# A change to a kernel

A Trainium2 kernel in raw Bass. Each change is traced through the code before it is run; then its result is given, and at the end why.

## The inputs

The reference program's inputs, by name, type and shape:

~~~text
x: float32 [1, 2048, 256]
ctx_1024: float32 [1, 1601, 256]
mask_BxSxS2_ik0: int32 [1, 2048, 1601]
g_xattn: float32 [2]
g_ffn: float32 [2]
L0_xattn_wq: float32 [256, 256]
L0_xattn_bq: float32 [256]
L0_xattn_wk: float32 [256, 256]
L0_xattn_bk: float32 [256]
L0_xattn_wv: float32 [256, 256]
L0_xattn_bv: float32 [256]
L0_xattn_wo: float32 [256, 256]
L0_xattn_bo: float32 [256]
L0_ffn_w1s: float32 [256, 1024]
L0_ffn_w2s: float32 [256, 1024]
L0_ffn_w3s: float32 [1024, 256]
L0_ffn_W1: float32 [8, 256, 1024]
L0_ffn_W2: float32 [8, 256, 1024]
L0_ffn_W3: float32 [8, 1024, 256]
L0_ffn_Wg: float32 [256, 8]
L1_xattn_wq: float32 [256, 256]
L1_xattn_bq: float32 [256]
L1_xattn_wk: float32 [256, 256]
L1_xattn_bk: float32 [256]
L1_xattn_wv: float32 [256, 256]
L1_xattn_bv: float32 [256]
L1_xattn_wo: float32 [256, 256]
L1_xattn_bo: float32 [256]
L1_ffn_W_gate_router: float32 [256, 8]
L1_ffn_expert_bias: float32 [8]
L1_ffn_Wg: float32 [8, 256, 192]
L1_ffn_Wu: float32 [8, 256, 192]
L1_ffn_Wd: float32 [8, 192, 256]
L1_ffn_Wg_s: float32 [256, 192]
L1_ffn_Wu_s: float32 [256, 192]
L1_ffn_Wd_s: float32 [192, 256]
~~~

## The kernel

This version passes the check below. Parts that the changes do not touch are left out, as marked.

~~~python
from contextlib import ExitStack
import concourse.bass as bass
from concourse import mybir
F32 = mybir.dt.float32
BF16 = mybir.dt.bfloat16
I32 = mybir.dt.int32
ALU = mybir.AluOpType
ACT = mybir.ActivationFunctionType
AX = mybir.AxisListType
P = 128
T = 2048
D = 256
S = 1601
H = 16
DK = D // H
DB = D // P
QT = T // P
KT = -(-S // P)
CH = 512
NC = T // CH
HALF = 1024
PART = 3
# ... lines 23 to 32 stand in the diff
def keys_of(kt):
    return min(P, S - kt * P)
def wait(eng, sem, value, apart=False):
    if isinstance(value, int):
        if value > 0:
            eng.wait_ge(sem, value)
    else:
        eng.wait_ge(sem, value)
        if apart:
            eng.nop(nofuse=True)
class Scope:
    used = []
    def __init__(self, nc, ctx, stage):
        self.nc, self.ctx, self.stage = nc, ctx, stage
    def sb(self, name, shape, dt):
        return self.ctx.enter_context(self.nc.sbuf_tensor(f"{self.stage}_{name}", shape, dt))
    def ps(self, name, shape, dt):
        return self.ctx.enter_context(self.nc.psum_tensor(f"{self.stage}_{name}", shape, dt))
    def sem(self, name):
        made = self.ctx.enter_context(self.nc.semaphore(f"{self.stage}_{name}"))
        Scope.used.append(made.num)
        return made
def clear_semaphores(nc):
    numbers = sorted(set(Scope.used))
    Scope.used.clear()
    runs = []
    for n in numbers:
        if runs and runs[-1][1] == n:
            runs[-1][1] = n + 1
        else:
            runs.append([n, n + 1])
    with nc.Block() as block:
        @block.gpsimd
        def _(pool):
            for first, end in runs:
                pool.sem_clear(range(first, end))
def make_constants(nc, io, const):
    with ExitStack() as ctx:
        sc = Scope(nc, ctx, "const")
        filled, made, gates_in, gated = sc.sem("filled"), sc.sem("made"), sc.sem("gates_in"), sc.sem("gated")
        raw = sc.sb("raw_gates", [P, 4], F32)
        block = ctx.enter_context(nc.Block())
        @block.gpsimd
        def _(pool):
            pool.memset(const["ident"][:, :], 0.0).then_inc(filled, 1)
            pool.memset(const["ident_bf"][:, :], 0.0).then_inc(filled, 1)
            for n, m in enumerate((const["ident"], const["ident_bf"])):
                pool.wait_ge(filled, n + 1)
                pool.affine_select(out=m[:, :], in_=m[:, :], compare_op=ALU.not_equal, fill=1.0, base=0,
                                   pattern=[[-1, P]], channel_multiplier=1).then_inc(made, 1)
            pool.memset(const["ones"][:, :], 1.0).then_inc(filled, 1)
            pool.memset(const["earlier"][:, :], 1.0).then_inc(filled, 1)
            pool.wait_ge(filled, 4)
            pool.affine_select(out=const["earlier"][:, :], in_=const["earlier"][:, :], compare_op=ALU.is_gt, fill=0.0,
                               base=0, pattern=[[1, P]], channel_multiplier=-1).then_inc(made, 1)
            pool.wait_ge(made, 3)
            for n in range(const["number"].shape[1]):
                pool.memset(const["number"][:, n:n + 1], float(n)).then_inc(made, 1)
        @block.sync
        def _(sp):
            for n, g in enumerate(("g_xattn", "g_ffn")):
                sp.dma_start(raw[:, 2 * n:2 * n + 2],
                             io[g].rearrange("(a n) -> a n", a=1).broadcast_to([P, 2])).then_inc(gates_in, 16)
        @block.scalar
        def _(act):
            act.wait_ge(gates_in, 32)
            act.activation(const["gates"][:, :], raw[:, :], ACT.Tanh).then_inc(gated, 1)
def prepare_context(nc, io, const, scratch):
    with ExitStack() as ctx:
        sc = Scope(nc, ctx, "ctx")
# ... lines 103 to 119 left out
        turned, copied = sc.sem("turned"), sc.sem("copied")
# ... lines 121 to 125 left out
        block = ctx.enter_context(nc.Block())
        KCH = PIECES
        @block.gpsimd
        def _(pool):
            pool.memset(zeros[:, :, :], 0.0).then_inc(zeroed, 1)
        @block.sync
        def _(sp):
# ... lines 133 to 144 left out
            for l in range(2):
                for part in range(PART):
                    sp.wait_ge(split, 5 * l + (1, 3, 5)[part])
                    for b in range(DB):
                        sp.dma_start(scratch["k"][l, part, b * P:(b + 1) * P, :], k_part[:, part, b]).then_inc(stored, 16)
            sp.wait_ge(v_added, KT)
            for l in range(2):
                sp.dma_start(scratch["v"][l, 0:(KT - 1) * P, :].rearrange("(t p) d -> p t d", p=P),
                             v_out[:, 0:KT - 1, l]).then_inc(stored, 16)
                sp.dma_start(scratch["v"][l, (KT - 1) * P:S, :], v_out[0:keys_of(KT - 1), KT - 1, l]).then_inc(stored, 16)
# ... lines 155 to 159 left out
        def _(pe):
            pe.wait_ge(w_in, 16 * NW)
            for n in range(NW):
                if n >= 2:
                    pe.wait_ge(copied, n - 1)
# ... lines 165 to 168 left out
                last.then_inc(turned, 1)
            pe.wait_ge(b_in, 64)
            last = pe.transpose(bank[2][:, 0:4 * DB], b_nat[:, :], const["ident"][0:4 * DB, 0:4 * DB]).then_inc(turned, 1)
            pe.wait_ge(c_in, 32)
            for kt in range(KT):
                if kt >= 2:
                    pe.wait_ge(c_copied, kt - 1)
                kn = keys_of(kt)
# ... lines 177 to 180 left out
            pe.wait_ge(copied, NW + 1)
            pe.wait_ge(c_copied, KT)
            for n, (l, b, c) in enumerate(k_tiles()):
                if n >= 2:
                    pe.wait_ge(k_copied, n - 1)
                k0, kn = KCH[c]
# ... lines 187 to 190 left out
            for kt in range(KT):
                if kt >= 2:
                    pe.wait_ge(v_added, kt - 1)
                kn = keys_of(kt)
# ... lines 195 to 199 left out
        def _(act):
            act.dma_start(c_nat[:, 0:KT - 1], io["ctx_1024"][0, 0:(KT - 1) * P, :].rearrange("(t p) d -> p t d", p=P))\
                .then_inc(c_in, 16)
            act.dma_start(c_nat[0:keys_of(KT - 1), KT - 1], io["ctx_1024"][0, (KT - 1) * P:S, :]).then_inc(c_in, 16)
            for l in range(2):
                for dst, name in ((bv[:, l], f"L{l}_xattn_bv"), (const["bo"][:, l], f"L{l}_xattn_bo")):
                    act.dma_start(dst, io[name].rearrange("(a n) -> a n", a=1).broadcast_to([P, D])).then_inc(bv_in, 16)
            for n in range(NW):
                l, w = divmod(n, 4)
                dst = (const["wq_t"][:, l], wk_t[:, l], wv_t[:, :, l], const["wo_t"][:, l])[w]
                act.wait_ge(turned, n + 1)
                act.activation(dst, bank[n % 2][:, :].rearrange("p (b d) -> p b d", b=DB), ACT.Copy).then_inc(copied, 1)
            act.wait_ge(turned, NW + 1)
            act.activation(const["bqk"][:, :], bank[2][:, 0:4 * DB], ACT.Copy).then_inc(copied, 1)
            act.wait_ge(copied, NW + 1)
            for n, (l, b, c) in enumerate(k_tiles()):
                k0, kn = KCH[c]
# ... lines 217 to 222 left out
        def _(dve):
            for kt in range(KT):
                kn = keys_of(kt)
# ... lines 226 to 237 left out
            for kt in range(KT):
                kn = keys_of(kt)
                dve.wait_ge(v_ready, kt + 1)
                dve.tensor_tensor(v_out[0:kn, kt].rearrange("p l d -> p (l d)"), bank[6 + kt % 2][0:kn, :],
                                  bv[0:kn].rearrange("p l d -> p (l d)"), ALU.add).then_inc(v_added, 1)
def split_parts(dve, full, rest, parts, split, base):
    dve.tensor_copy(parts[0], full).then_inc(split, 1)
    dve.wait_ge(split, base + 1)
    dve.tensor_tensor(rest, full, parts[0], ALU.subtract).then_inc(split, 1)
    dve.wait_ge(split, base + 2)
    dve.tensor_copy(parts[1], rest).then_inc(split, 1)
    dve.wait_ge(split, base + 3)
# ... lines 250 to 284 stand in the diff
        @block.scalar
        def _(act):
# ... lines 287 to 293 stand in the diff
        sc = Scope(nc, ctx, stage)
        LD = 4
        x_in = sc.sb("x_in", [P, QT, D], F32)
        stats = sc.sb("stats", [P, QT, 6], F32)
        mv = sc.sb("mv", [P, QT, 2], F32)
        var = sc.sb("var", [P, QT], F32)
        std = sc.sb("std", [P, QT], F32)
        inv = sc.sb("inv", [P, QT], F32)
        bank = [sc.ps(f"bank{n}", [P, CH], F32) for n in range(4)]
        landed = [sc.sem(f"landed{n}") for n in range(LD)]
        counted, spread, stable, rooted, inverted = (sc.sem(n) for n in ("counted", "spread", "stable", "rooted", "inverted"))
        scaled, turned = sc.sem("scaled"), sc.sem("turned")
        copied = [sc.sem("copied_dve"), sc.sem("copied_act")]
        block = ctx.enter_context(nc.Block())
# ... lines 308 to 310 left out
        def _(sp):
            for n in range(LD):
                sp.dma_start(x_in[:, n * per:(n + 1) * per], x_tiles[:, n * per:(n + 1) * per]).then_inc(landed[n], 16)
        def copy_out(n, copy, eng):
            eng.wait_ge(turned, n + 1)
            copy(x_nt[:, :, 2 * n * P:2 * (n + 1) * P].rearrange("p b (t q) -> p t b q", t=2),
                 bank[n % 4][:, :].rearrange("p (t b q) -> p t b q", t=2, b=DB)).then_inc(copied[n % 2], 1)
        @block.vector
        def _(dve):
            for t in range(QT):
                if t % per == 0:
                    dve.wait_ge(landed[t // per], 16)
                dve.bn_stats(stats[:, t], x_in[:, t]).then_inc(counted, 1)
            for t in range(QT):
                dve.wait_ge(counted, t + 1)
                dve.bn_aggr(mv[:, t], stats[:, t]).then_inc(spread, 1)
            dve.wait_ge(spread, QT)
            dve.tensor_scalar(var[:, :], mv[:, :, 1], 1e-5, None, ALU.add).then_inc(stable, 1)
            dve.wait_ge(rooted, 1)
            dve.reciprocal(inv[:, :], std[:, :]).then_inc(inverted, 1)
            dve.wait_ge(inverted, 1)
            for t in range(QT):
                dve.tensor_scalar(x_n[:, t], x_in[:, t], mv[:, t, 0:1], inv[:, t:t + 1], ALU.subtract, ALU.mult)\
                    .then_inc(scaled, 1)
            for n in range(0, QT // 2, 2):
                copy_out(n, dve.tensor_copy, dve)
        @block.scalar
        def _(act):
            act.wait_ge(stable, 1)
            act.activation(std[:, :], var[:, :], ACT.Sqrt).then_inc(rooted, 1)
            for n in range(1, QT // 2, 2):
                copy_out(n, lambda o, i: act.activation(o, i, ACT.Copy), act)
        @block.tensor
        def _(pe):
            for n in range(QT // 2):
                if n >= 4:
                    pe.wait_ge(copied[n % 2], (n - 4) // 2 + 1)
                for t in (2 * n, 2 * n + 1):
                    pe.wait_ge(scaled, t + 1)
                    for b in range(DB):
                        last = pe.transpose(bank[n % 4][:, ((t % 2) * DB + b) * P:((t % 2) * DB + b + 1) * P],
                                            x_n[:, t, b * P:(b + 1) * P], const["ident"][:, :])
                last.then_inc(turned, 1)
def project_queries(nc, const, scratch, l, x_nt):
    with ExitStack() as ctx:
        sc = Scope(nc, ctx, f"q{l}")
        full = sc.sb("full", [P, DB, T], F32)
        rest = sc.sb("rest", [P, DB, T], F32)
        part = sc.sb("part", [P, PART, DB, T], BF16)
        bank = [sc.ps(f"bank{n}", [P, CH], F32) for n in range(4)]
        ready, added, split, stored = sc.sem("ready"), sc.sem("added"), sc.sem("split"), sc.sem("stored")
        block = ctx.enter_context(nc.Block())
# ... lines 363 to 365 left out
        def _(pe):
            for n, (b, c) in enumerate(tiles):
                if n >= 4:
                    pe.wait_ge(added, n - 3)
                for db in range(DB):
                    last = pe.matmul(bank[n % 4][:, :], const["wq_t"][:, l, db, b * P:(b + 1) * P],
                                     x_nt[:, db, c * CH:(c + 1) * CH], start=(db == 0), stop=(db == DB - 1))
                last.then_inc(ready, 1)
        @block.vector
        def _(dve):
            for n, (b, c) in enumerate(tiles):
                dve.wait_ge(ready, n + 1)
                dve.tensor_scalar(full[:, b, c * CH:(c + 1) * CH], bank[n % 4][:, :],
                                  const["bqk"][:, 2 * l * DB + b:2 * l * DB + b + 1], scale, ALU.add, ALU.mult)\
                    .then_inc(added, 1)
            for b in range(DB):
                dve.wait_ge(added, NC * (b + 1))
                split_parts(dve, full[:, b], rest[:, b], [part[:, n, b] for n in range(PART)], split, 5 * b)
        @block.sync
        def _(sp):
            for b in range(DB):
                for n in range(PART):
# ... lines 388 to 404 stand in the diff
        inv_sum = sc.sb("inv_sum", [P, RING, NC, NC], F32)
        s_bank = [sc.ps(f"s_bank{n}", [P, HALF], F32) for n in range(2)]
        p_bank = [sc.ps(f"p_bank{n}", [P, CH], F32) for n in range(RING)]
        o_bank = sc.ps("o_bank", [P, CH], F32)
        stack_in = [sc.sem(f"stack_in{n}") for n in range(RING)]
        values_in = sc.sem("values_in")
        tail_zero = sc.sem("tail_zero")
        fixed = sc.sem("fixed")
        v_ready = sc.sem("v_ready")
# ... lines 414 to 423 left out
        block = ctx.enter_context(nc.Block())
        LOADS = 9
        GROUPS_K = [(0, 3), (3, 2), (5, 1)]
        GROUPS_Q = [(0, 0), (1, 0), (2, 0), (3, 1), (4, 1), (5, 2)]
        PER = QT * NP
        cuts = [PER * s // KT for s in range(KT + 1)]
        ENTRIES = PER + 2
        assert ENTRIES % RING == 0
        def entries(mx, tail, fresh):
# ... lines 433 to 439 stand in the diff
        def entries_before(i):
            if isinstance(i, int) and i < 2:
                return PER * i
            return i * ENTRIES - 3 if not isinstance(i, int) or i <= H else H * ENTRIES - 1
        def ring_of(i, n):
            return ((entries_before(i) if isinstance(i, int) else 0) + n) % RING
        def bank_of(i, n):
            return p_bank[ring_of(i, n)]
        def iterations(eng, body):
# ... lines 449 to 457 left out
        def score_step(i, slot, s, tail, fresh):
            if s < LATE:
                return (i - 2, (slot - 2) % RING, KT - LATE + s) if tail else None
            return (i - 1, (slot - 1) % RING, s - LATE) if fresh and s < KT else None
        def pv_step(i, slot, s, tail, fresh):
            if s <= LATE:
                return (i - 2, (slot - 2) % RING, KT - LATE + s - 1) if tail else None
            return (i - 1, (slot - 1) % RING, s - 1 - LATE) if fresh else None
        @block.sync
        def _(sp):
# ... lines 468 to 481 stand in the diff
                    prev = (slot - 1) % RING
                    for n in range(PART):
                        sp.dma_start(q_st[ROWS + n:ROWS + n + 1, prev].rearrange("a (t q) -> a t q", q=P),
                                     m_part[:, prev, n, :]).then_inc(max_in, 16)
                if not isinstance(i, int) or i + 1 < H:
                    if tail:
                        wait(sp, score_ready, (i - 1) * (2 * KT), apart=True)
                    load(i + 1, (slot + 1) % RING)
            def loop_body(i, slot, mx, tail, fresh):
                body(i, slot, mx, tail, fresh)
            for i in range(4):
                body(i, i % RING, True, i >= 2, i >= 1)
            with sp.Fori(4, H - RING, RING) as j:
                for u in range(RING):
                    body(j + u, (4 + u) % RING, True, True, True)
            for i in range(H - RING, H + 1):
                body(i, i % RING, True, True, True)
        @block.gpsimd
        def _(pool):
            pool.memset(values[:, KT - 1], 0.0).then_inc(tail_zero, 1)
            pool.wait_ge(tail_zero, 1)
            pool.memset(k_st[ROWS:AUG, :, :], 1.0).then_inc(fixed, 1)
# ... lines 504 to 510 stand in the diff
                    if not isinstance(i, int) or i >= RING:
                        wait(pool, pv_done, (i - 2) * KT, apart=True)
                    pool.tensor_copy(v_st[:, slot, :, 0:DK], values[:, :, bass.ds(i * DK, DK)]).then_inc(v_ready, 1)
            iterations(pool, body)
        @block.tensor
        def _(pe):
            pe.wait_ge(fixed, 3)
            def entry(i, slot, what, n):
                wait(pe, entry_done, entries_before(i) + (n - RING + 1))
                bank = bank_of(i, n)
# ... lines 521 to 528 left out
                else:
                    t, c = divmod(what, NP)
                    k0, kn = PIECES[c]
# ... lines 532 to 534 left out
            def scores(h, hs, kt, half):
                kn = keys_of(kt)
                if not isinstance(h, int) or 2 * (KT * h + kt) + half >= 2:
                    wait(pe, exp_done, h * (2 * KT) + (2 * kt + half - 1))
# ... lines 539 to 547 left out
            def times_values(h, hs, kt):
                kn = keys_of(kt)
# ... lines 550 to 553 left out
                wait(pe, exp_done, h * (2 * KT) + (2 * kt + 2))
# ... lines 555 to 559 left out
            def body(i, slot, mx, tail, fresh):
                if mx:
                    wait(pe, stack_in[slot], (i - slot) * (16 * LOADS // RING) + 16 * LOADS)
                listed, _ = entries(mx, tail, fresh)
                for s in range(KT):
                    now, before = score_step(i, slot, s, tail, fresh), pv_step(i, slot, s, tail, fresh)
# ... lines 566 to 583 left out
        def _(act):
            def body(i, slot, mx, tail, fresh):
                sums_at = number_of_sums(not isinstance(i, int) or i <= H, True, True)
                for s in range(KT):
                    now = score_step(i, slot, s, tail, fresh)
                    if now:
                        h, hs, kt = now
                        kn = keys_of(kt)
                        if not isinstance(h, int) or KT * h + kt >= RING:
                            wait(act, pv_done, h * KT + (kt - 2))
                        for half in range(2):
# ... lines 595 to 601 stand in the diff
                        act.activation(o_sb[:, :], o_bank[:, :], ACT.Copy).then_inc(o_copied, 1)
            iterations(act, body)
        @block.vector
        def _(dve):
            def piece(i, slot, what, n):
                t, c = divmod(what, NP)
                k0, kn = PIECES[c]
                dst = piece_max[:, slot, t, c:c + 1]
                wait(dve, entry_ready, entries_before(i) + (n + 1), apart=masked)
                if masked:
# ... lines 612 to 614 left out
                else:
                    dve.tensor_reduce(dst, bank_of(i, n)[:, 0:kn], AX.X, ALU.max).then_inc(entry_done, 1)
            def split_max(i, prev, n):
                wait(dve, entry_ready, entries_before(i) + (n + 1))
                turned = bank_of(i, n)[0:QT, 0:P]
                dve.tensor_scalar(m_part[:, prev, 0], turned, -1.0, None, ALU.mult).then_inc(max_split, 1)
                wait(dve, max_split, (i - 1) * 3 + 1)
                dve.scalar_tensor_tensor(out=m_rest[:, :], in0=turned, scalar=-1.0, in1=m_part[:, prev, 0],
                                         op0=ALU.mult, op1=ALU.subtract).then_inc(max_split, 1)
# ... lines 624 to 628 left out
            def norm(i, slot, n):
                wait(dve, entry_ready, entries_before(i) + (n + 1))
                sums = bank_of(i, n)[:, :].rearrange("p (b c v) -> p b c v", b=NC, v=VW)
                dve.reciprocal(inv_sum[:, slot], sums[:, :, :, DK]).then_inc(inverted, 1)
                wait(dve, inverted, i - 1, apart=True)
                out = attn[:, :, bass.ds((i - 2) * DK, DK)].rearrange("p (c b) d -> p b c d", b=NC)
                dve.tensor_tensor(out, sums[:, :, :, 0:DK], inv_sum[:, slot].unsqueeze(3).to_broadcast([P, NC, NC, DK]),
                                  ALU.mult).then_inc(entry_done, 1)
            def body(i, slot, mx, tail, fresh):
                listed, many = entries(mx, tail, fresh)
                for step in listed:
                    for what, n in step:
                        if what == "maxima":
                            split_max(i, (slot - 1) % RING, n)
                        elif what == "sums":
                            norm(i, slot, n)
                        else:
                            piece(i, slot, what, n)
                if mx:
# ... lines 648 to 653 stand in the diff
        x_in = sc.sb("x_in", [P, QT, D], F32)
        a_t = sc.sb("a_t", [P, DB, T], F32)
        biased = sc.sb("biased", [P, 2, D], F32)
        x_out = sc.sb("x_out", [P, QT, D], F32)
        lost = sc.sb("lost", [P, 3, QT], F32)
        t_bank = [sc.ps(f"t_bank{n}", [P, CH], F32) for n in range(4)]
        y_bank = [sc.ps(f"y_bank{n}", [P, D], F32) for n in range(4)]
        landed, marked, turned = sc.sem("landed"), sc.sem("marked"), sc.sem("turned")
        copied = sc.sem("copied")
        ready, with_bias, added, stored = sc.sem("ready"), sc.sem("with_bias"), sc.sem("added"), sc.sem("stored")
        block = ctx.enter_context(nc.Block())
        last_head = (H - 1) % RING
        @block.sync
        def _(sp):
            sp.dma_start(x_in[:, :, :], x_src.rearrange("(t p) d -> p t d", p=P)).then_inc(landed, 16)
            for n in range(4):
                sp.wait_ge(added, 4 * (n + 1))
                sp.dma_start(x_dst.rearrange("(t p) d -> p t d", p=P)[:, 4 * n:4 * n + 4],
                             x_out[:, 4 * n:4 * n + 4]).then_inc(stored, 16)
            sp.wait_ge(stored, 64)
        @block.tensor
        def _(pe):
            def turn(n):
                if n >= 4:
                    pe.wait_ge(copied, n - 3)
# ... lines 679 to 682 left out
                last.then_inc(turned, 1)
            turn(0)
            for n in range(QT // 2):
                if n + 1 < QT // 2:
                    turn(n + 1)
                pe.wait_ge(copied, n + 1)
# ... lines 689 to 696 left out
        def _(act):
            for n in range(QT // 2):
                act.wait_ge(turned, n + 1)
                act.activation(a_t[:, :, 2 * n * P:2 * (n + 1) * P].rearrange("p b (t q) -> p t b q", t=2),
                               t_bank[n % 4][:, :].rearrange("p (t b q) -> p t b q", t=2, b=DB), ACT.Copy)\
                    .then_inc(copied, 1)
        @block.vector
        def _(dve):
            if l == 0:
# ... lines 706 to 708 left out
                dve.tensor_scalar(lost[:, 1], lost[:, 0], 3.0e38, None, ALU.mult).then_inc(marked, 1)
# ... lines 710 to 714 left out
            dve.wait_ge(landed, 16)
            for t in range(QT):
                dve.wait_ge(ready, t + 1)
                dve.scalar_tensor_tensor(out=biased[:, t % 2], in0=y_bank[t % 4][:, :], scalar=lost[:, 2, t:t + 1],
                                         in1=const["bo"][:, l], op0=ALU.add, op1=ALU.add).then_inc(with_bias, 1)
                dve.wait_ge(with_bias, t + 1)
                dve.scalar_tensor_tensor(out=x_out[:, t], in0=biased[:, t % 2], scalar=const["gates"][:, l:l + 1],
                                         in1=x_in[:, t], op0=ALU.mult, op1=ALU.add).then_inc(added, 1)
class Moe:
    def __init__(self, l):
        self.l = l
        self.F, self.FW = (1024, 128) if l == 0 else (192, 96)
        self.FT = self.F // self.FW
        self.HW = min(CH, self.F)
        self.HV = self.F // self.HW
        self.K = l + 1
        self.NS = (self.K * T + E * (P - 1)) // P
        self.pre = f"L{l}_ffn_"
        self.up = [("w1s", "W1"), ("w2s", "W2")] if l == 0 else [("Wg_s", "Wg"), ("Wu_s", "Wu")]
        self.down = ("w3s", "W3") if l == 0 else ("Wd_s", "Wd")
        self.router = "Wg" if l == 0 else "W_gate_router"
        self.func = ACT.Gelu if l == 0 else ACT.Silu
def route_and_share(nc, io, const, scratch, m, x_nt, x_n, acc, place, weight, slot_expert):
    l, F, FW, FT, NS, K = m.l, m.F, m.FW, m.FT, m.NS, m.K
    with ExitStack() as ctx:
        sc = Scope(nc, ctx, f"share{l}")
# ... lines 741 to 750 left out
        sums = sc.sb("sums", [P, 2, QT, E], F32)
        total = sc.sb("total", [P, QT, E], F32)
# ... lines 753 to 755 left out
        ends = sc.sb("ends", [P, 2, E], F32)
# ... lines 757 to 776 left out
        block = ctx.enter_context(nc.Block())
        tiles = [(c, f) for c in range(NC) for f in range(FT)]
        @block.sync
        def _(sp):
            sp.dma_start(w_rt[:, :, :], io[m.pre + m.router].rearrange("(b p) e -> p b e", p=P)).then_inc(router_in, 16)
            if l == 1:
                sp.dma_start(bias[:, :], io[m.pre + "expert_bias"].rearrange("(a n) -> a n", a=1).broadcast_to([P, E]))\
                    .then_inc(router_in, 16)
            for n in range(2):
                sp.dma_start(w_up[:, n], io[m.pre + m.up[n][0]].rearrange("(b p) f -> p b f", p=P)).then_inc(w_in, 16)
            sp.dma_start(w_dn[:, :, :], io[m.pre + m.down[0]].rearrange("(b p) f -> p b f", p=FW)).then_inc(w_in, 16)
        @block.gpsimd
        def _(pool):
            pool.wait_ge(placed, K)
            for k in range(K):
                for t in range(QT):
                    pool.indirect_dma_start(scratch["sorted"][l][:, :],
                                            bass.IndirectOffsetOnAxis(ap=place[:, k, t:t + 1], axis=0),
                                            x_n[:, t], None).then_inc(scattered, 16)
            pool.wait_ge(scattered, 16 * K * QT)
# ... lines 797 to 831 left out
        def _(act):
            act.wait_ge(logits_ready, 1)
            act.activation(scores[:, :, :], r_bank[:, :, :], ACT.Copy if l == 0 else ACT.Sigmoid).then_inc(logits_act, 1)
            for n, (c, f) in enumerate(tiles):
                act.wait_ge(gate_up[0], n + 1)
                if n >= 2:
                    act.wait_ge(hid_ready, n - 1)
                act.activation(g_act[:, n % 2], a_bank[n % 2][0:FW, :], m.func).then_inc(activated, 1)
        @block.vector
        def _(dve):
# ... lines 842 to 877 left out
            def place_tokens():
                dve.wait_ge(ranked, 1)
                then(dve.tensor_copy(total[:, :, :], c_bank[:, 1]))
                src, now = total[:, :, :], 0
                d = 1
                while d < QT:
# ... lines 884 to 886 left out
                    src, now, d = dst, 1 - now, 2 * d
# ... lines 888 to 926 left out
def run_slots(nc, io, const, scratch, m, slot_expert):
# ... lines 928 to 930 left out
    with ExitStack() as ctx:
        sc = Scope(nc, ctx, f"slots{l}")
# ... lines 933 to 955 left out
        block = ctx.enter_context(nc.Block())
        assert NS % 2 == 1
        first = lambda s, n=1: isinstance(s, int) and s < n
# ... lines 959 to 1133 left out
def collect(nc, const, scratch, m, acc, place, weight, x_src, x_dst):
    l, K = m.l, m.K
    with ExitStack() as ctx:
        sc = Scope(nc, ctx, f"collect{l}")
        back = sc.sb("back", [P, K, QT, D], F32)
        x_in = sc.sb("x_in", [P, QT, D], F32)
        x_landed, summed, final, stored = sc.sem("x_landed"), sc.sem("summed"), sc.sem("final"), sc.sem("stored")
        gathered = const["gathered"][l]
        block = ctx.enter_context(nc.Block())
        @block.gpsimd
        def _(pool):
            for t in range(QT):
                for k in range(K):
                    pool.indirect_dma_start(back[:, k, t], None, scratch["back"][l][:, :],
                                            bass.IndirectOffsetOnAxis(ap=place[:, k, t:t + 1], axis=0))\
                        .then_inc(gathered[t], 16)
            for t in range(QT):
                pool.wait_ge(gathered[t], 16 * K)
        @block.sync
        def _(sp):
            sp.dma_start(x_in[:, :, :], x_src.rearrange("(t p) d -> p t d", p=P)).then_inc(x_landed, 16)
            for n in range(4):
                sp.wait_ge(final, 4 * (n + 1))
                sp.dma_start(x_dst.rearrange("(t p) d -> p t d", p=P)[:, 4 * n:4 * n + 4],
                             acc[:, 4 * n:4 * n + 4]).then_inc(stored, 16)
            sp.wait_ge(stored, 64)
        @block.vector
        def _(dve):
            dve.wait_ge(x_landed, 16)
            for t in range(QT):
                dve.wait_ge(gathered[t], 16 * K)
                for k in range(K):
                    if l == 0:
                        dve.tensor_tensor(acc[:, t], acc[:, t], back[:, k, t], ALU.add).then_inc(summed, 1)
                    else:
                        dve.scalar_tensor_tensor(out=acc[:, t], in0=back[:, k, t], scalar=weight[:, k, t:t + 1],
                                                 in1=acc[:, t], op0=ALU.mult, op1=ALU.add).then_inc(summed, 1)
                    dve.wait_ge(summed, K * t + k + 1)
                dve.scalar_tensor_tensor(out=acc[:, t], in0=acc[:, t], scalar=const["gates"][:, 2 + l:3 + l],
                                         in1=x_in[:, t], op0=ALU.mult, op1=ALU.add).then_inc(final, 1)
def flamingo_kernel(nc, io, out):
    Scope.used.clear()
    scratch = {
        "k": nc.dram_tensor("k_parts", [2, PART, D, S], BF16, kind="Internal").ap(),
        "q": nc.dram_tensor("q_parts", [PART, D, T], BF16, kind="Internal").ap(),
        "v": nc.dram_tensor("v_rows", [2, S, D], F32, kind="Internal").ap(),
        "sorted": [nc.dram_tensor(f"sorted{l}", [Moe(l).NS * P, D], F32, kind="Internal").ap() for l in range(2)],
        "back": [nc.dram_tensor(f"back{l}", [Moe(l).NS * P, D], F32, kind="Internal").ap() for l in range(2)],
# ... lines 1182 to 1184 left out
    with ExitStack() as ctx:
        sc = Scope(nc, ctx, "keep")
        const = {
            "ident": sc.sb("ident", [P, P], F32), "ident_bf": sc.sb("ident_bf", [P, P], BF16),
            "number": sc.sb("number", [P, Moe(1).NS], F32),
            "ones": sc.sb("ones", [P, P], F32),
            "earlier": sc.sb("earlier", [P, P], F32),
            "scattered": [ctx.enter_context(nc.semaphore(f"scattered{l}")) for l in range(2)],
            "gathered": [[ctx.enter_context(nc.semaphore(f"gathered{l}_{t}")) for t in range(QT)] for l in range(2)],
# ... lines 1194 to 1200 left out
        for l in range(2):
            if l:
                clear_semaphores(nc)
            with ExitStack() as part:
                keep = Scope(nc, part, f"keep_q{l}")
                x_nt, x_n = keep.sb("x_nt", [P, DB, T], F32), keep.sb("x_n", [P, QT, D], F32)
                normalise(nc, const, f"norm_q{l}", x_of[2 * l], x_nt, x_n)
                project_queries(nc, const, scratch, l, x_nt)
            with ExitStack() as part:
# ... lines 1210 to 1223 stand in the diff
                m = Moe(l)
                acc = keep.sb("acc", [P, QT, D], F32)
                place, weight = keep.sb("place", [P, m.K, QT], I32), keep.sb("weight", [P, m.K, QT], F32)
                slot_expert = keep.sb("slot_expert", [P, m.NS], I32)
                with ExitStack() as rows:
                    keep_x = Scope(nc, rows, f"keep_x{l}")
                    x_nt, x_n = keep_x.sb("x_nt", [P, DB, T], F32), keep_x.sb("x_n", [P, QT, D], F32)
                    normalise(nc, const, f"norm_f{l}", x_of[2 * l + 1], x_nt, x_n)
                    route_and_share(nc, io, const, scratch, m, x_nt, x_n, acc, place, weight, slot_expert)
# ... lines 1233 to 1239 left out
def kernel(**inputs):
# ... lines 1241 to 1245 left out
    arrays, io = {}, {}
    for name in _INS:
        a = _np.ascontiguousarray(inputs[name])
        arrays[f"in_{name}_dram"] = a
        io[name] = nc.dram_tensor(f"in_{name}_dram", a.shape, _mybir.dt.from_np(a.dtype), kind="ExternalInput").ap()
# ... lines 1251 to 1255 left out
~~~

## The check

Each version is built for the chip and then run in the instruction-level simulator with its race detector on. The run must end, and the outputs must be finite and agree with the reference within bounds. A version can fail by a data race, a semaphore race, a deadlock, NaN or inf, wrong values, a read of memory that it has not written, or a refusal by the build. The simulator fills memory that was never written with NaN and refuses most reads of bytes that still belong to an earlier tile.

## Change 1, to the kernel above

~~~diff
--- before.py
+++ after.py
@@ -23,10 +23,9 @@
 ROWS = 6 * DK
 AUG = ROWS + PART
 PIECES = [(0, 401), (401, 400), (801, 400), (1201, 400)]
-NP = len(PIECES)
 VW = 32
-NEG = -1.0e30
-LATE = 3
+NEG = -float(2 ** 100)
+WINDOW = CH
 E = 8
 RING = 3
 assert sum(n for _, n in PIECES) == S
@@ -250,35 +249,106 @@
     dve.tensor_tensor(rest, rest, parts[1], ALU.subtract).then_inc(split, 1)
     dve.wait_ge(split, base + 4)
     dve.tensor_copy(parts[2], rest).then_inc(split, 1)
-def prepare_mask(nc, io, const, mask_q, mask_k):
+class Keys:
+    def __init__(self, first, size, pieces, late, maxima_at):
+        self.first, self.S, self.pieces = first, size, pieces
+        self.KT = -(-size // P)
+        self.late = late
+        self.maxima_at = maxima_at
+        self.copy_at = min(late + 1, self.KT - 2)
+        self.sums_at = self.copy_at + 1
+        assert sum(n for _, n in pieces) == size and self.KT % RING == 1
+    def keys_of(self, kt):
+        return min(P, self.S - kt * P)
+    def slice(self, k0, size):
+        return slice(k0, k0 + size) if isinstance(self.first, int) else bass.ds(self.first + k0, size)
+def scan_mask(nc, io, const, mask_q, window):
     with ExitStack() as ctx:
-        sc = Scope(nc, ctx, "mask")
-        raw = sc.sb("raw", [P, 2, S], I32)
-        FIRST = 8
-        turn = [sc.ps(f"turn{n}", [P, 2 * FIRST * P], BF16) for n in range(2)]
-        landed = [sc.sem("landed0"), sc.sem("landed1")]
-        made, turned, copied = sc.sem("made"), sc.sem("turned"), sc.sem("copied")
+        sc = Scope(nc, ctx, "scan")
+        RAW = 3
+        raw = sc.sb("raw", [P, RAW, S], I32)
+        ones = sc.sb("ones", [P, 1], BF16)
+        key_int = sc.sb("key_int", [1, S], I32)
+        key = sc.sb("key", [1, S], F32)
+        unseen = sc.sb("unseen", [1, 2, S], F32)
+        junk = sc.sb("junk", [1, 2, S], F32)
+        ends = sc.sb("ends", [1, 4], F32)
+        total = sc.ps("total", [1, 4 * CH], F32)
+        landed = [sc.sem(f"landed{n}") for n in range(RAW)]
+        made, one_made, summed, numbered, stepped = (sc.sem(n) for n in ("made", "one_made", "summed", "numbered", "stepped"))
+        FAR = 4096.0
         block = ctx.enter_context(nc.Block())
-        kl = keys_of(KT - 1)
         @block.sync
         def _(sp):
             for t in range(QT):
-                if t >= 2:
-                    sp.wait_ge(made, t - 1)
-                sp.dma_start(raw[:, t % 2], io["mask_BxSxS2_ik0"][0, t * P:(t + 1) * P, :]).then_inc(landed[t % 2], 16)
+                if t >= RAW:
+                    sp.wait_ge(made, t - RAW + 1)
+                sp.dma_start(raw[:, t % RAW], io["mask_BxSxS2_ik0"][0, t * P:(t + 1) * P, :])\
+                    .then_inc(landed[t % RAW], 16)
+        @block.gpsimd
+        def _(pool):
+            pool.memset(ones[:, :], 1.0).then_inc(one_made, 1)
+            pool.iota(key_int[:, :], pattern=[[1, S]], base=0, channel_multiplier=0).then_inc(numbered, 1)
+            pool.wait_ge(numbered, 1)
+            pool.tensor_copy(key[:, :], key_int[:, :]).then_inc(numbered, 1)
+        @block.tensor
+        def _(pe):
+            pe.wait_ge(one_made, 1)
+            for t in range(QT):
+                pe.wait_ge(made, t + 1)
+                for k0 in range(0, S, CH):
+                    kn = min(CH, S - k0)
+                    last = pe.matmul(total[:, k0:k0 + kn], ones[:, :], mask_q[:, t, k0:k0 + kn], start=(t == 0),
+                                     stop=(t == QT - 1))
+            last.then_inc(summed, 1)
         @block.vector
         def _(dve):
             for t in range(QT):
-                dve.wait_ge(landed[t % 2], 16 * (t // 2 + 1))
-                dve.tensor_scalar(mask_q[:, t], raw[:, t % 2], 0.0, NEG, ALU.is_equal, ALU.mult).then_inc(made, 1)
+                dve.wait_ge(landed[t % RAW], 16 * (t // RAW + 1))
+                dve.tensor_scalar(mask_q[:, t], raw[:, t % RAW], 0.0, NEG, ALU.is_equal, ALU.mult).then_inc(made, 1)
+            dve.wait_ge(summed, 1)
+            dve.wait_ge(numbered, 2)
+            for n in range(2):
+                dve.tensor_scalar(unseen[:, n], total[:, 0:S], NEG * (T - 0.5), (-FAR, FAR)[n], ALU.is_lt, ALU.mult)\
+                    .then_inc(stepped, 1)
+            dve.wait_ge(stepped, 2)
+            dve.tensor_tensor(junk[:, 0], unseen[:, 0], key[:, :], ALU.add).then_inc(stepped, 1)
+            dve.tensor_tensor(junk[:, 1], unseen[:, 1], key[:, :], ALU.add).then_inc(stepped, 1)
+            dve.wait_ge(stepped, 4)
+            dve.tensor_reduce(ends[:, 0:1], junk[:, 1], AX.X, ALU.min).then_inc(stepped, 1)
+            dve.tensor_reduce(ends[:, 1:2], junk[:, 0], AX.X, ALU.max).then_inc(stepped, 1)
+            dve.wait_ge(stepped, 6)
+            dve.tensor_scalar(ends[:, 2:3], ends[:, 0:1], float(S - WINDOW), None, ALU.min).then_inc(stepped, 1)
+            dve.wait_ge(stepped, 7)
+            dve.scalar_tensor_tensor(out=ends[:, 3:4], in0=ends[:, 2:3], scalar=float(WINDOW), in1=ends[:, 1:2],
+                                     op0=ALU.add, op1=ALU.is_gt).then_inc(stepped, 1)
+            dve.wait_ge(stepped, 8)
+            dve.tensor_copy(window[:, :], ends[:, 2:4]).then_inc(stepped, 1)
+def prepare_mask(nc, const, keys, mask_all, mask_q, mask_k):
+    with ExitStack() as ctx:
+        sc = Scope(nc, ctx, f"mask{keys.KT}")
+        KT = keys.KT
+        FIRST = min(8, KT)
+        turn = [sc.ps(f"turn{n}", [P, 2 * FIRST * P], BF16) for n in range(2)]
+        cut, turned, copied = sc.sem("cut"), sc.sem("turned"), sc.sem("copied")
+        block = ctx.enter_context(nc.Block())
+        kl = keys.keys_of(KT - 1)
+        runs = [(p, a, b) for p, a, b in ((P, 0, min(FIRST, KT - 1)), (P, FIRST, KT - 1), (kl, KT - 1, KT)) if a < b]
+        whole = mask_q is mask_all
+        @block.vector
+        def _(dve):
+            if not whole:
+                for t in range(QT):
+                    dve.tensor_copy(mask_q[:, t], mask_all[:, t, keys.slice(0, keys.S)]).then_inc(cut, 1)
         @block.tensor
         def _(pe):
             for t in range(QT):
-                pe.wait_ge(made, t + 1)
+                if not whole:
+                    pe.wait_ge(cut, t + 1)
                 if t >= 2:
-                    pe.wait_ge(copied, 3 * (t - 1))
+                    pe.wait_ge(copied, len(runs) * (t - 1))
                 for kt in range(KT):
-                    kn = keys_of(kt)
+                    kn = keys.keys_of(kt)
                     last = pe.transpose(turn[t % 2][0:kn, kt * P:(kt + 1) * P], mask_q[:, t, kt * P:kt * P + kn],
                                         const["ident_bf"][:, :])
                 last.then_inc(turned, 1)
@@ -287,7 +357,7 @@
             for t in range(QT):
                 act.wait_ge(turned, t + 1)
                 src = turn[t % 2][:, :].rearrange("p (k q) -> p k q", q=P)
-                for p, a, b in ((P, 0, FIRST), (P, FIRST, KT - 1), (kl, KT - 1, KT)):
+                for p, a, b in runs:
                     act.activation(mask_k[0:p, a:b, t * P:(t + 1) * P], src[0:p, a:b], ACT.Copy).then_inc(copied, 1)
 def normalise(nc, const, stage, src, x_nt, x_n):
     with ExitStack() as ctx:
@@ -388,17 +458,19 @@
                     sp.wait_ge(split, 5 * b + (1, 3, 5)[n])
                     sp.dma_start(scratch["q"][n, b * P:(b + 1) * P, :], part[:, n, b]).then_inc(stored, 16)
             sp.wait_ge(stored, 16 * DB * PART)
-def attend(nc, const, scratch, l, attn, row_max, mask_q=None, mask_k=None):
+def attend(nc, const, scratch, l, keys, attn, row_max, mask_q=None, mask_k=None):
     masked = mask_q is not None
+    S, KT, LATE, PIECES, NP, keys_of = keys.S, keys.KT, keys.late, keys.pieces, len(keys.pieces), keys.keys_of
+    tail_rows = S - (KT - 1) * P
     with ExitStack() as ctx:
-        sc = Scope(nc, ctx, f"attend{l}")
+        sc = Scope(nc, ctx, f"attend{l}_{KT}")
         k_st = sc.sb("k_st", [AUG, RING, S], BF16)
         q_st = sc.sb("q_st", [AUG, RING, T], BF16)
         values = sc.sb("values", [P, KT, D], F32)
         v_st = sc.sb("v_st", [P, RING, KT, VW], F32)
         probs = sc.sb("probs", [P, RING, T], F32)
         piece_max = sc.sb("piece_max", [P, RING, QT, NP], F32)
-        junk = sc.sb("junk", [P, RING, 401], BF16)
+        junk = sc.sb("junk", [P, RING, PIECES[0][1]], BF16)
         m_rest = sc.sb("m_rest", [QT, P], F32)
         m_part = sc.sb("m_part", [QT, RING, PART, P], BF16)
         o_sb = sc.sb("o_sb", [P, CH], F32)
@@ -433,7 +505,9 @@
             steps, n = [], 0
             for s in range(KT):
                 now = list(range(cuts[s], cuts[s + 1])) if mx else []
-                now += ["maxima"] * (s == 1 and fresh) + ["sums"] * (s == LATE + 2 and tail)
+                if fresh and s == keys.maxima_at[0]:
+                    now.insert(keys.maxima_at[1] if mx else 0, "maxima")
+                now += ["sums"] * (s == keys.sums_at and tail)
                 steps.append([(what, n + k) for k, what in enumerate(now)])
                 n += len(now)
             return steps, n
@@ -468,14 +542,15 @@
             def load(h, slot):
                 ch = bass.ds(h * DK, DK)
                 for g, n in GROUPS_K:
-                    sp.dma_start(k_st[g * DK:(g + n) * DK, slot], scratch["k"][l, 0:n, ch, :]).then_inc(stack_in[slot], 16)
+                    sp.dma_start(k_st[g * DK:(g + n) * DK, slot], scratch["k"][l, 0:n, ch, keys.slice(0, S)]).then_inc(stack_in[slot], 16)
                 for g, n in GROUPS_Q:
                     sp.dma_start(q_st[g * DK:(g + 1) * DK, slot], scratch["q"][n, ch, :]).then_inc(stack_in[slot], 16)
             load(0, 0)
-            sp.dma_start(values[:, 0:KT - 1], scratch["v"][l, 0:(KT - 1) * P, :].rearrange("(t p) d -> p t d", p=P))\
-                .then_inc(values_in, 16)
-            sp.wait_ge(tail_zero, 1)
-            sp.dma_start(values[0:keys_of(KT - 1), KT - 1], scratch["v"][l, (KT - 1) * P:S, :]).then_inc(values_in, 16)
+            for kt in range(KT):
+                if kt == KT - 1 and tail_rows < P:
+                    sp.wait_ge(tail_zero, 1)
+                sp.dma_start(values[0:keys_of(kt), kt], scratch["v"][l, keys.slice(kt * P, keys_of(kt)), :])\
+                    .then_inc(values_in, 16)
             def body(i, slot, mx, tail, fresh):
                 if fresh:
                     wait(sp, max_split, i * 3)
@@ -504,7 +579,7 @@
             pool.wait_ge(fixed, 1)
             pool.memset(v_st[:, :, :, DK:DK + 1], 1.0).then_inc(fixed, 1)
             pool.memset(v_st[:, :, :, DK + 1:VW], 0.0).then_inc(fixed, 1)
-            pool.wait_ge(values_in, 32)
+            pool.wait_ge(values_in, 16 * KT)
             pool.wait_ge(tail_zero, 1)
             def body(i, slot, mx, tail, fresh):
                 if mx:
@@ -595,7 +670,7 @@
                             wait(act, score_ready, h * (2 * KT) + (2 * kt + half + 1))
                             act.activation(probs[0:kn, (kt + hs) % RING, half * HALF:(half + 1) * HALF],
                                            s_bank[half][0:kn, :], ACT.Exp).then_inc(exp_done, 1)
-                    if s == LATE + 1 and tail:
+                    if s == keys.copy_at and tail:
                         wait(act, pv_done, (i - 1) * KT)
                         if not isinstance(i, int) or i >= 3:
                             wait(act, entry_ready, entries_before(i - 1) + sums_at)
@@ -648,6 +723,27 @@
                     wait(dve, entry_done, entries_before(i) + many)
                     dve.tensor_reduce(row_max[:, slot, :], piece_max[:, slot], AX.X, ALU.max).then_inc(max_ready, 1)
             iterations(dve, body)
+def attend_masked(nc, io, const, scratch, everything, attn, row_max):
+    with ExitStack() as part:
+        sc = Scope(nc, part, "keep_mask")
+        mask_all = sc.sb("mask_all", [P, QT, S], BF16)
+        window = sc.sb("window", [1, 2], I32)
+        scan_mask(nc, io, const, mask_all, window)
+        start = nc.values_load(window[0:1, 0:1], min_val=0, max_val=S - WINDOW)
+        fits = nc.values_load(window[0:1, 1:2], min_val=0, max_val=1)
+        with nc.If(fits == 1):
+            with ExitStack() as masks:
+                keys = Keys(start, WINDOW, [(0, WINDOW)], 2, (0, 2))
+                sm = Scope(nc, masks, "window")
+                mask_q, mask_k = sm.sb("mask_q", [P, QT, keys.S], BF16), sm.sb("mask_k", [P, keys.KT, T], BF16)
+                prepare_mask(nc, const, keys, mask_all, mask_q, mask_k)
+                attend(nc, const, scratch, 0, keys, attn, row_max, mask_q, mask_k)
+        with nc.Else():
+            with ExitStack() as masks:
+                sm = Scope(nc, masks, "everything")
+                mask_k = sm.sb("mask_k", [P, KT, T], BF16)
+                prepare_mask(nc, const, everything, mask_all, mask_all, mask_k)
+                attend(nc, const, scratch, 0, everything, attn, row_max, mask_all, mask_k)
 def project_out(nc, const, l, attn, row_max, x_src, x_dst):
     with ExitStack() as ctx:
         sc = Scope(nc, ctx, f"out{l}")
@@ -1210,14 +1306,11 @@
                 sp = Scope(nc, part, f"keep_a{l}")
                 attn = sp.sb("attn", [P, QT, D], F32)
                 row_max = sp.sb("row_max", [P, RING, QT], F32)
-                with ExitStack() as masks:
-                    mask_q = mask_k = None
-                    if l == 0:
-                        sm = Scope(nc, masks, "keep_mask")
-                        mask_q = sm.sb("mask_q", [P, QT, S], BF16)
-                        mask_k = sm.sb("mask_k", [P, KT, T], BF16)
-                        prepare_mask(nc, io, const, mask_q, mask_k)
-                    attend(nc, const, scratch, l, attn, row_max, mask_q, mask_k)
+                everything = Keys(0, S, PIECES, 3, (1, 5))
+                if l == 0:
+                    attend_masked(nc, io, const, scratch, everything, attn, row_max)
+                else:
+                    attend(nc, const, scratch, l, everything, attn, row_max)
                 project_out(nc, const, l, attn, row_max, x_of[2 * l], x_of[2 * l + 1])
             with ExitStack() as part:
                 keep = Scope(nc, part, f"keep_f{l}")
~~~

### Trace

1. Hunks in order.
   - Constants: `NP` and `LATE` leave the globals, `NEG` becomes -2^100, `WINDOW` = 512.
   - `Keys` is new. `scan_mask` is new: `raw` with 3 slots, `total` in PSUM, `ends`, `window`.
   - `prepare_mask`: `FIRST`, `runs`, `cut`.
   - `attend`: sizes from `keys`, `junk` width, position of "maxima", steps of "sums" and of the o copy, dynamic key slices, values loaded tile by tile, wait `16 * KT`.
   - `attend_masked`: two loaded values, If and Else. The caller changes to match.

2. `scan_mask`, raw ring. Tile t uses slot t%3. SP waits `made` >= t-2 for t>=3, so t=3 waits for 1 (tile 0 consumed) and t=15 waits for 13 (tile 12 consumed). DVE waits landed[t%3] >= 16*(t//3+1), so t=15 waits for 96 on landed[0], its sixth load. Slot reuse is gated, so one slot never has two DMAs in flight. Closed.

3. `total` is [1, 2048] fp32, four banks. The pieces 0, 512, 1024 and 1536 (65 columns) each sit in their own bank. Does `start=(t == 0)` of one piece clear another? The Trainium skill, page "PSUM — Partial Sum Buffer", limits the clear to the bank written, so no. The sum of 2048 terms of -2^100 is exact. The threshold is 2047.5*NEG, so only a column masked in all rows passes `is_lt`. DVE waits `summed` before reading. PE waits `one_made` for `ones` and `made` for `mask_q`. Operands are bf16 into fp32 PSUM: legal.

4. `ends`. `junk[:,1]` has +4096 on unseen keys, so its min is the first seen key; `junk[:,0]` has -4096, so its max is the last seen key. Start = min(first, 1089), and fits = start+512 > last. `stepped` is waited at 2, 4, 6, 7 and 8, each before the dependent read. The key numbers are waited with `numbered` >= 2. `window` is loaded after the block has ended, the same boundary over which every stage hands on its data. Maximum start 1089 + 512 = 1601 stays in bounds.

5. `prepare_mask`. Window: KT=4, FIRST=4, kl=128, runs (128,0,3) and (128,3,4). At t=2 PE waits for copied >= 2, both copies of tile 0. `turn` holds 2*4*128*2 = 2048 bytes, one bank. Full: three runs, at t=2 copied >= 3. `cut` t+1 guards the copied `mask_q`. Closed.

6. Space. Full branch in bytes:
   - attn and row_max 16576, mask_all 51232, mask_k 53248.
   - attend: 9606+12288+13312+4992+24576+768+2406+512+2304+2048+192 = 73004.
   - constants whose shapes show or follow from use, about 12300.

   That gives about 206400 of about 212,800. The growth over the earlier kernel is only `window`. The window branch is far smaller in the masks it adds and in attend. PSUM in attend is 4+3+1 = 8 banks as before.

7. Entries in the window: NP=1, PER=16, ENTRIES=18, divisible by 3. cuts are 0,4,8,12,16. "maxima" is inserted at index 2 of step 0, "sums" at step 3. For the full keys cuts[1]=4 and cuts[2]=9, so index 5 is the old append place. entries_before(2) = 33 = 16+17. Slots agree mod 3.

8. Pipeline with late=2. Steps 0 and 1 score kt 2 and 3 of head i-2; steps 2 and 3 score kt 0 and 1 of head i-1. PV at steps 0, 1, 2 takes kt 1, 2, 3, and step 3 takes kt 0 of the next head. ACT copies o at step 2, waiting pv_done (i-1)*4. Can that deadlock? The last PV of head i-2 needs exp_done of its kt 3, which ACT gave in step 1, and the step-2 score's exp comes before the copy in ACT's own code. No cycle appears in printed lines; the order inside a PE step stands in lines left out. Maxima at step 0 precede the scores of head i-1 at step 2. At i=H+1 the copy is at step 2 and sums at step 3, both inside range(4).

9. Probability ring: slot (kt+hs)%3 needs KT%3 = 1, and 4%3 = 1. The pv_done wait h*KT+(kt-2) frees the tile three back. Head 1, kt 0 waits for 2, so tile 1 is done; index 4 uses slot 1, the slot of tile 1. Closed.

10. Values load. Window: `tail_rows` = 512 - 3*128 = 128. SP runs kt=0 to 3, and the gate is `if kt == KT - 1 and tail_rows < P: sp.wait_ge(tail_zero, 1)`. With 128 < 128 false, SP issues the DMA into `values[0:128, 3]` with no wait. Does anyone else write those bytes? The unchanged Pool code starts with `pool.memset(values[:, KT - 1], 0.0).then_inc(tail_zero, 1)`, with no condition on `tail_rows`. It zeroes all 128 partitions of tile 3.

11. Does some other wait order the two? SP's earlier work in this block is `load(0, 0)` and three values DMAs, none printed with a wait on Pool. Pool waits only on its own `tail_zero` and `fixed` before `values_in` >= 64, and that wait comes after the memset. So the memset and the DMA both write `values[:, 3]` and nothing orders them. If the memset landed last, 128 keys would have zero values. For the full keys tail_rows = 65, the wait is made and the memset is ordered.

12. Is this branch reached? It runs when all seen keys lie within 512 columns. The input mask is not shown; the change exists for such a mask. The later Pool `tensor_copy` of values waits for 64 and for `tail_zero`, which orders the reader but not the two writers.

13. Weighing. Scan arithmetic, rings, banks and space close. The one fault found is the unordered pair on `values[:, KT - 1]` in the window branch, and it is unordered on every schedule once that branch runs. Residual doubt is about the input mask, the builder's handling of If, and the count of semaphores, which cannot be formed. The forecast is a data race.

Verdict before the run: it fails with a data race (chance of passing: 12 in 100).

### Result

The version failed with a data race.

~~~text
RaceCondition: Single-core race (core 0)
WRITE(attend0_4_values) without proper synchronization with prior op WRITE(attend0_4_values) which is Pool instruction #57, but this WRITE is only synchronized with Pool instructions through #56. The current op is SDMA packets on HWDGE queue of SP (qSPDynamicHW) engines 0,1,2,3,4,5,6,7,8,9,10,11,12,13,14,15 (#84 on engine 0).
Prior Instruction I-1539 :  PL Memset out=[dt.float32@attend0_4_values_set+768:[[1024, 128], [1, 256]]] mode=Const constant=0  update:S[attend0_4_tail_zero]++1
Current Instruction I-1294 :  SP DMACopy out=[dt.float32@attend0_4_values_set+768:[[1024, 128], [1, 256]], R64[SP_bcreg0_lo:SP_bcreg0_hi]] in=[dt.float32@v_rows_set:R[SP_tmp_1292][[256, 128], [1, 256]], R64[SP_bcreg0_lo:SP_bcreg0_hi]] queue=qSPDynamicHW mode=Copy oob_is_err=True cce_op=AluOpType.bypass single_packet=False ant_dge_precooked=True  update:S[attend0_4_values_in]+=16
~~~

## Trying a fix

Steps 10 and 11 found this. Pool #57, the `attend0_4_values` memset at offset +768 (tile 3), races with the SP DMA, synchronized only through #56. The repair restores the `tail_zero` wait for `tail_rows` = 128; SP's condition is the fault.

~~~diff
--- before.py
+++ after.py
@@ -548,5 +548,5 @@
             load(0, 0)
             for kt in range(KT):
-                if kt == KT - 1 and tail_rows < P:
+                if kt == KT - 1:
                     sp.wait_ge(tail_zero, 1)
                 sp.dma_start(values[0:keys_of(kt), kt], scratch["v"][l, keys.slice(kt * P, keys_of(kt)), :])\
~~~

SP now waits for `tail_zero` before every DMA into the last values tile, so the memset is ordered before it in both branches. Pool raises that semaphore before any wait on SP, so no cycle arises, and `values_in` still reaches 16 * KT. No space or count changes. The risk left is a second fault behind the first, in left-out lines that use the new step positions, or in the If and Else. Chance of passing: 84 in 100.

The patched version stopped with an error in the simulator.

~~~text
RuntimeError: Attempt to wait on semaphore #135 slots0_rows_in0 but uncleared and last updated by const_made
~~~

### A second try, on top of the first

The first fault no longer shows: the run got past the values DMA to `slots0_rows_in0`. Another fault, hidden by it, shows. `slots0_rows_in0` received semaphore #135, which `const_made` had raised and nothing had cleared. `clear_semaphores(nc)` runs only under `if l:`, so layer 0 must fit in numbers not yet used. The change added the semaphores of `scan_mask` and built `prepare_mask` and `attend` twice, once per branch; both builds take numbers although one branch runs. Numbers likely come round again inside layer 0, at `run_slots`. A repair can clear the finished stages' numbers before reuse. Directly after `attend_masked` every printed earlier stage has ended, and the clear lies outside If and Else. `scattered` and `gathered` bypass `Scope.sem` and stay untouched.

~~~diff
--- before.py
+++ after.py
@@ -1310,4 +1310,5 @@
                 if l == 0:
                     attend_masked(nc, io, const, scratch, everything, attn, row_max)
+                    clear_semaphores(nc)
                 else:
                     attend(nc, const, scratch, l, everything, attn, row_max)
~~~

The new block clears every number listed since the start, `const_made` included, before `run_slots` can take it again. The remaining layer 0 stages are then listed afresh and cleared at the start of layer 1, whose own demand is unchanged. SBUF use is untouched. The risks are a `Scope` semaphore held across stages in left-out lines, a wrap inside layer 0 still too early, or a later fault not yet reached. Chance of passing: 84 in 100.

The patched version passed the check.

The passing run confirms both cures together: the `tail_zero` wait and the clear after `attend_masked`; it was not run on a chip. The second message shows that number 135 was given first to `const_made` and later to `slots0_rows_in0`; how numbers are handed out is not printed, so that they wrap stays a guess. No run shows that the Else branch executed. In the window branch the first patch orders a memset whose bytes the DMA then overwrites whole. Putting the memset and its waits under `tail_rows < P` would also mend it.

## Why change 1 failed

The rule, from the check and the first message, is that two writes of the same bytes need an order. Pool's waits for `values_in` and `tail_zero` order the later reader, not the two writers. The earlier kernel waited on `tail_zero` before its tail DMA, whatever the size of that tile. A chip is exposed too: by the code, a memset landing last leaves the values of 128 window keys zero. How often it would happen is unknown.

The second message gives another rule: a semaphore that one stage has raised must be cleared before a later stage waits on it under a new name. A wait for at least a count could otherwise pass on the old stage's count. Before the change, one clear between the layers was enough for the check. The change raised the number of semaphores made in layer 0, and the added clear inside layer 0 restores the rule.

The trace in hindsight. Steps 10 and 11 decided the first fault, and they hold. Step 12's doubt whether the branch is reached is settled by the name `attend0_4_values`, which carries KT = 4. Step 13 left the count of semaphores open, and the second fault lay there; it was not forecast. Step 8 rested partly on left-out PE lines and said so. Step 13's doubt about the If is settled for the window branch only: the patched version leaves `attend_masked` as the change wrote it and passes.

To carry over. When a wait before a write is made conditional on a shape, check that the write it was ordering against is under the same condition, and evaluate the condition for each new shape, here a last tile of exactly 128 rows. When a change adds stages or builds one twice, check also that semaphores are cleared before their numbers are used again.
